# Layer-1 phase: row gathers for a later batch issued piece by piece between the expert subtractions on the Pool queue, with the slot copy on the Vector engine moved earlier

A Trainium2 kernel in raw Bass, reviewed for correctness before it was run.

## The reference

~~~python
import numpy as np
import jax
import jax.numpy as jnp
def _softmax(x, axis=-1):
    return jax.nn.softmax(x, axis=axis)
def _gelu(x):
    return jax.nn.gelu(x, approximate=True)
def _silu(x):
    return jax.nn.silu(x)
def _sigmoid(x):
    return jax.nn.sigmoid(x)
def _layernorm(x, axis=-1, eps=1e-05):
    m = jnp.mean(x, axis=axis, keepdims=True)
    v = jnp.var(x, axis=axis, keepdims=True)
    return (x - m) / jnp.sqrt(v + eps)
def _scatter_add(tgt, idx, src, axis=0):
    return tgt.at[idx].add(src)
def _segment_sum(src, seg, n):
    return jax.ops.segment_sum(src, seg, n)
kernel_name = 'mk_prb_d2_jaxref_r4_d173a2'
def setup_inputs(seed: int=0):
    np.random.seed(seed)
    _w = jnp.asarray
    def _L0_attn_setup():
        import jax, jax.numpy as jnp
        import numpy as np
        import math
        DIM = 256
        N_HEADS = 16
        HEAD_DIM = DIM // N_HEADS
        B, S = (2, 512)
        key = jax.random.key(seed)
        k_x, k_wqkv, k_bqkv, k_wout, k_bout = jax.random.split(key, 5)
        scale_in = 1.0 / math.sqrt(DIM)
        x = jax.random.normal(k_x, (B, S, DIM), dtype=jnp.float32)
        Wqkv = jax.random.uniform(k_wqkv, (N_HEADS, DIM, 3 * HEAD_DIM), dtype=jnp.float32, minval=-scale_in, maxval=scale_in)
        bqkv = jax.random.uniform(k_bqkv, (N_HEADS, 3 * HEAD_DIM), dtype=jnp.float32, minval=-scale_in, maxval=scale_in)
        Wout = jax.random.uniform(k_wout, (DIM, DIM), dtype=jnp.float32, minval=-scale_in, maxval=scale_in)
        bout = jax.random.uniform(k_bout, (DIM,), dtype=jnp.float32, minval=-scale_in, maxval=scale_in)
        return {'x': x, 'Wqkv': Wqkv, 'bqkv': bqkv, 'Wout': Wout, 'bout': bout}
    _L0_attn_in = _L0_attn_setup()
    def _L0_ffn_setup():
        import jax, jax.numpy as jnp
        import numpy as np
        from jax import lax
        D = 256
        H = 352
        E = 8
        K = 2
        ROUTER_SCALE = 1.0
        def _expert(x, w1, b1, w3, b3, w2, b2):
            h = jax.nn.silu((x @ w1 + b1) * (x @ w3 + b3))
            return h @ w2 + b2
        key = jax.random.key(seed)
        ks = jax.random.split(key, 16)
        s = 0.02
        inp = {'x': jax.random.normal(ks[0], (2, 512, D), dtype=jnp.float32), 'gate_w': jax.random.normal(ks[1], (E, D), dtype=jnp.float32) * s, 'gate_b': jax.random.normal(ks[2], (E,), dtype=jnp.float32) * s, 'w1': jax.random.normal(ks[3], (E, D, H), dtype=jnp.float32) * s, 'b1': jax.random.normal(ks[4], (E, H), dtype=jnp.float32) * s, 'w3': jax.random.normal(ks[5], (E, D, H), dtype=jnp.float32) * s, 'b3': jax.random.normal(ks[6], (E, H), dtype=jnp.float32) * s, 'w2': jax.random.normal(ks[7], (E, H, D), dtype=jnp.float32) * s, 'b2': jax.random.normal(ks[8], (E, D), dtype=jnp.float32) * s, 'sw1': jax.random.normal(ks[9], (D, H), dtype=jnp.float32) * s, 'sb1': jax.random.normal(ks[10], (H,), dtype=jnp.float32) * s, 'sw3': jax.random.normal(ks[11], (D, H), dtype=jnp.float32) * s, 'sb3': jax.random.normal(ks[12], (H,), dtype=jnp.float32) * s, 'sw2': jax.random.normal(ks[13], (H, D), dtype=jnp.float32) * s, 'sb2': jax.random.normal(ks[14], (D,), dtype=jnp.float32) * s}
        return inp
    _L0_ffn_in = _L0_ffn_setup()
    def _L1_attn_setup():
        import jax, jax.numpy as jnp
        import numpy as np
        B, S, D = (4, 2048, 256)
        N = 4
        K = D // N
        Z_BIAS_MIN, Z_BIAS_MAX = (-2.0, 2.0)
        def _binop(q_i, q_j):
            a_i, b_i = q_i
            a_j, b_j = q_j
            return (a_i * a_j, a_j * b_i + b_j)
        key = jax.random.key(seed)
        k0, k1, k2, k3 = jax.random.split(key, 4)
        scale = 1.0 / np.sqrt(D)
        x = jax.random.normal(k0, (B, S, D), jnp.float32)
        Wz = jax.random.normal(k1, (N, D, K), jnp.float32) * scale
        z_biases = jnp.asarray(np.linspace(Z_BIAS_MIN, Z_BIAS_MAX, N).astype(np.float32))
        bz = jnp.broadcast_to(z_biases[:, None], (N, K))
        Wh = jax.random.normal(k2, (N, D, K), jnp.float32) * scale
        bh = jnp.zeros((N, K), jnp.float32)
        Wg = jax.random.normal(k3, (D, D), jnp.float32) * scale
        bg = jnp.zeros((D,), jnp.float32)
        return {'x': x, 'Wz': Wz, 'bz': bz, 'Wh': Wh, 'bh': bh, 'Wg': Wg, 'bg': bg}
    _L1_attn_in = _L1_attn_setup()
    def _L1_ffn_setup():
        import jax, jax.numpy as jnp
        import numpy as np
        DIM = 256
        LATENT = 128
        INTER = 128
        SHARED = 1024
        E = 8
        TOPK = 2
        NGROUP = 2
        TOPKG = 1
        NORM_TOPK = True
        SCALE = 1.0
        B, S = (2, 256)
        def relu2(x):
            r = jnp.maximum(x, 0.0)
            return r * r
        key = jax.random.key(seed)
        ks = jax.random.split(key, 8)
        def w(k, shape, std=0.02):
            return jax.random.normal(k, shape, dtype=jnp.float32) * std
        return {'x': jax.random.normal(ks[0], (B, S, DIM), dtype=jnp.float32), 'gate': w(ks[1], (E, DIM)), 'corr_bias': jnp.zeros((E,), jnp.float32), 'w1': w(ks[2], (E, INTER, LATENT)), 'w2': w(ks[3], (E, LATENT, INTER)), 'fc1_w': w(ks[4], (LATENT, DIM)), 'fc2_w': w(ks[5], (DIM, LATENT)), 'up_w': w(ks[6], (SHARED, DIM)), 'down_w': w(ks[7], (DIM, SHARED))}
    _L1_ffn_in = _L1_ffn_setup()
    _d = {'L0_attn_x': _L0_attn_in['x'], 'L0_attn_Wqkv': _L0_attn_in['Wqkv'], 'L0_attn_bqkv': _L0_attn_in['bqkv'], 'L0_attn_Wout': _L0_attn_in['Wout'], 'L0_attn_bout': _L0_attn_in['bout'], 'L0_ffn_gate_w': _L0_ffn_in['gate_w'], 'L0_ffn_gate_b': _L0_ffn_in['gate_b'], 'L0_ffn_w1': _L0_ffn_in['w1'], 'L0_ffn_b1': _L0_ffn_in['b1'], 'L0_ffn_w3': _L0_ffn_in['w3'], 'L0_ffn_b3': _L0_ffn_in['b3'], 'L0_ffn_w2': _L0_ffn_in['w2'], 'L0_ffn_b2': _L0_ffn_in['b2'], 'L0_ffn_sw1': _L0_ffn_in['sw1'], 'L0_ffn_sb1': _L0_ffn_in['sb1'], 'L0_ffn_sw3': _L0_ffn_in['sw3'], 'L0_ffn_sb3': _L0_ffn_in['sb3'], 'L0_ffn_sw2': _L0_ffn_in['sw2'], 'L0_ffn_sb2': _L0_ffn_in['sb2'], 'L1_attn_Wz': _L1_attn_in['Wz'], 'L1_attn_bz': _L1_attn_in['bz'], 'L1_attn_Wh': _L1_attn_in['Wh'], 'L1_attn_bh': _L1_attn_in['bh'], 'L1_attn_Wg': _L1_attn_in['Wg'], 'L1_attn_bg': _L1_attn_in['bg'], 'L1_ffn_gate': _L1_ffn_in['gate'], 'L1_ffn_corr_bias': _L1_ffn_in['corr_bias'], 'L1_ffn_w1': _L1_ffn_in['w1'], 'L1_ffn_w2': _L1_ffn_in['w2'], 'L1_ffn_fc1_w': _L1_ffn_in['fc1_w'], 'L1_ffn_fc2_w': _L1_ffn_in['fc2_w'], 'L1_ffn_up_w': _L1_ffn_in['up_w'], 'L1_ffn_down_w': _L1_ffn_in['down_w']}
    _x0 = _d['L0_attn_x']
    _d['L0_attn_x'] = jax.random.normal(jax.random.fold_in(jax.random.key(seed), 1), (8, 512, 256), dtype=_x0.dtype)
    del _x0
    return _d
def reference(L0_attn_x, L0_attn_Wqkv, L0_attn_bqkv, L0_attn_Wout, L0_attn_bout, L0_ffn_gate_w, L0_ffn_gate_b, L0_ffn_w1, L0_ffn_b1, L0_ffn_w3, L0_ffn_b3, L0_ffn_w2, L0_ffn_b2, L0_ffn_sw1, L0_ffn_sb1, L0_ffn_sw3, L0_ffn_sb3, L0_ffn_sw2, L0_ffn_sb2, L1_attn_Wz, L1_attn_bz, L1_attn_Wh, L1_attn_bh, L1_attn_Wg, L1_attn_bg, L1_ffn_gate, L1_ffn_corr_bias, L1_ffn_w1, L1_ffn_w2, L1_ffn_fc1_w, L1_ffn_fc2_w, L1_ffn_up_w, L1_ffn_down_w):
    def _L0_attn_ref(x, Wqkv, bqkv, Wout, bout):
        import jax, jax.numpy as jnp
        import numpy as np
        import math
        DIM = 256
        N_HEADS = 16
        HEAD_DIM = DIM // N_HEADS
        B, S = (2, 512)
        b, s, d = x.shape
        qkv = jnp.einsum('bsd,hde->bhse', x, Wqkv) + bqkv[None, :, None, :]
        q, k, v = jnp.split(qkv, 3, axis=-1)
        score = jnp.einsum('bhsd,bhtd->bhst', q, k)
        causal = jnp.tril(jnp.ones((s, s), dtype=bool))
        score = jnp.where(causal[None, None], score, -jnp.inf)
        attn = jax.nn.softmax(score / jnp.sqrt(jnp.asarray(HEAD_DIM, x.dtype)), axis=-1)
        y = jnp.einsum('bhst,bhtd->bhsd', attn, v)
        y = jnp.transpose(y, (0, 2, 1, 3)).reshape(b, s, d)
        out = y @ Wout + bout
        return out
    def _L0_ffn_ref(x, gate_w, gate_b, w1, b1, w3, b3, w2, b2, sw1, sb1, sw3, sb3, sw2, sb2):
        import jax, jax.numpy as jnp
        import numpy as np
        from jax import lax
        D = 256
        H = 352
        E = 8
        K = 2
        ROUTER_SCALE = 1.0
        def _expert(x, w1, b1, w3, b3, w2, b2):
            h = jax.nn.silu((x @ w1 + b1) * (x @ w3 + b3))
            return h @ w2 + b2
        shape = x.shape
        xf = x.reshape(-1, D)
        T = xf.shape[0]
        scores = jax.nn.softmax(xf @ gate_w.T, axis=-1)
        biased = scores + gate_b
        _, idx = lax.top_k(biased, K)
        w = jnp.take_along_axis(scores, idx, axis=-1) * ROUTER_SCALE
        rw = jnp.zeros((T, E), dtype=xf.dtype).at[jnp.arange(T)[:, None], idx].add(w)
        h = jax.nn.silu((jnp.einsum('td,edh->teh', xf, w1) + b1) * (jnp.einsum('td,edh->teh', xf, w3) + b3))
        oe = jnp.einsum('teh,ehd->ted', h, w2) + b2
        y = jnp.einsum('te,ted->td', rw, oe)
        z = _expert(xf, sw1, sb1, sw3, sb3, sw2, sb2)
        return (y + z).reshape(shape)
    def _L1_attn_ref(x, Wz, bz, Wh, bh, Wg, bg):
        import jax, jax.numpy as jnp
        import numpy as np
        B, S, D = (4, 2048, 256)
        N = 4
        K = D // N
        Z_BIAS_MIN, Z_BIAS_MAX = (-2.0, 2.0)
        def _binop(q_i, q_j):
            a_i, b_i = q_i
            a_j, b_j = q_j
            return (a_i * a_j, a_j * b_i + b_j)
        b_, s_, d_ = x.shape
        z = jax.nn.sigmoid(jnp.einsum('bsd,ndk->bsnk', x, Wz) + bz)
        h_tilde = jnp.einsum('bsd,ndk->bsnk', x, Wh) + bh
        a = (1.0 - z).reshape(b_, s_, d_)
        bb = (z * h_tilde).reshape(b_, s_, d_)
        _, h = jax.lax.associative_scan(_binop, (a, bb), axis=1)
        gate = jax.nn.sigmoid(jnp.einsum('bsd,de->bse', h, Wg) + bg)
        return gate * h
    def _L1_ffn_ref(x, gate, corr_bias, w1, w2, fc1_w, fc2_w, up_w, down_w):
        import jax, jax.numpy as jnp
        import numpy as np
        DIM = 256
        LATENT = 128
        INTER = 128
        SHARED = 1024
        E = 8
        TOPK = 2
        NGROUP = 2
        TOPKG = 1
        NORM_TOPK = True
        SCALE = 1.0
        B, S = (2, 256)
        def relu2(x):
            r = jnp.maximum(x, 0.0)
            return r * r
        Bv, Sv, D = x.shape
        xf = x.reshape(-1, D)
        N = xf.shape[0]
        scores = jax.nn.sigmoid(xf.astype(jnp.float32) @ gate.T)
        sfc = scores + corr_bias
        gs = E // NGROUP
        if NGROUP > 1:
            group_scores = jax.lax.top_k(sfc.reshape(N, NGROUP, gs), 2)[0].sum(-1)
            gidx = jax.lax.top_k(group_scores, TOPKG)[1]
            gmask = jnp.zeros((N, NGROUP), sfc.dtype).at[jnp.arange(N)[:, None], gidx].set(1.0)
            smask = jnp.repeat(gmask, gs, axis=1)
            sfc = jnp.where(smask > 0, sfc, 0.0)
        sel = jax.lax.top_k(sfc, TOPK)[1]
        top_scores = jnp.take_along_axis(scores, sel, axis=1)
        if NORM_TOPK:
            top_scores = top_scores / (top_scores.sum(-1, keepdims=True) + 1e-20)
        flat = sel.reshape(-1)
        perm = jnp.argsort(flat, stable=True)
        sorted_eid = flat[perm]
        scores_sorted = top_scores.reshape(-1)[perm]
        tok = perm // TOPK
        lat = xf @ fc1_w.T
        xs = lat[tok]
        out = jnp.zeros_like(xs)
        for e in range(E):
            he = relu2(xs @ w1[e].T) @ w2[e].T
            out = jnp.where((sorted_eid == e)[:, None], he, out)
        out = out * scores_sorted[:, None]
        comb = jnp.zeros((N, LATENT), out.dtype).at[tok].add(out)
        routed = comb @ fc2_w.T * SCALE
        shared = relu2(xf @ up_w.T) @ down_w.T
        return (routed + shared).reshape(Bv, Sv, D)
    x = L0_attn_x
    xn = _layernorm(x, axis=-1)
    x = x + _L0_attn_ref(xn, L0_attn_Wqkv, L0_attn_bqkv, L0_attn_Wout, L0_attn_bout) + _L0_ffn_ref(xn, L0_ffn_gate_w, L0_ffn_gate_b, L0_ffn_w1, L0_ffn_b1, L0_ffn_w3, L0_ffn_b3, L0_ffn_w2, L0_ffn_b2, L0_ffn_sw1, L0_ffn_sb1, L0_ffn_sw3, L0_ffn_sb3, L0_ffn_sw2, L0_ffn_sb2)
    xn = _layernorm(x, axis=-1)
    x = x + _L1_attn_ref(xn, L1_attn_Wz, L1_attn_bz, L1_attn_Wh, L1_attn_bh, L1_attn_Wg, L1_attn_bg) + _L1_ffn_ref(xn, L1_ffn_gate, L1_ffn_corr_bias, L1_ffn_w1, L1_ffn_w2, L1_ffn_fc1_w, L1_ffn_fc2_w, L1_ffn_up_w, L1_ffn_down_w)
    return x
_drawn_inputs = setup_inputs
def setup_inputs(seed=0):
    import zlib
    import numpy as np
    out = dict(_drawn_inputs(seed))
    spreads = {'L1_attn_bh': (0.0, 0.8), 'L1_attn_bg': (0.0, 2.0), 'L1_ffn_corr_bias': (0.0, 0.8)}
    factors = {'L0_ffn_gate_w': 8.0,
     'L0_ffn_gate_b': 8.0,
     'L0_ffn_w1': 8.0,
     'L0_ffn_b1': 8.0,
     'L0_ffn_w3': 8.0,
     'L0_ffn_b3': 8.0,
     'L0_ffn_w2': 8.0,
     'L0_ffn_b2': 8.0,
     'L0_ffn_sw1': 2.874,
     'L0_ffn_sb1': 8.0,
     'L0_ffn_sw3': 2.859,
     'L0_ffn_sb3': 8.0,
     'L0_ffn_sw2': 2.864,
     'L1_ffn_gate': 8.0,
     'L1_ffn_w1': 8.0,
     'L1_ffn_w2': 8.0,
     'L1_ffn_fc1_w': 8.0,
     'L1_ffn_fc2_w': 8.0,
     'L1_attn_Wz': 8.0,
     'L1_attn_bz': 8.0,
     'L1_attn_Wh': 8.0,
     'L1_attn_Wg': 8.0,
     'L1_ffn_up_w': 8.0,
     'L1_ffn_down_w': 8.0}
    for name, (base, spread) in spreads.items():
        noise = np.random.default_rng([zlib.crc32(name.encode()), seed]).standard_normal(out[name].shape)
        drawn = base * np.exp(spread * noise) if base else spread * noise
        out[name] = jnp.asarray(drawn.astype(out[name].dtype))
    for name, factor in factors.items():
        out[name] = (out[name] * factor).astype(out[name].dtype)
    return out
~~~

## The kernel before

This version passed the check below.

Parts that the change does not touch are left out, as marked.

~~~python
from contextlib import ExitStack
import concourse.bass as bass
from concourse import mybir
F32 = mybir.dt.float32
F16 = mybir.dt.float16
BF16 = mybir.dt.bfloat16
I32 = mybir.dt.int32
U32 = mybir.dt.uint32
ALU = mybir.AluOpType
ACT = mybir.ActivationFunctionType
AX = mybir.AxisListType
P = 128
NB, S, D = 8, 512, 256
T = NB * S
DC = D // P
TT = S // P
NH, HD = 16, 16
E = 8
EPS = 1e-5
H0 = 352
HT = [(0, 128), (128, 128), (256, 96)]
ETOK = 256
NX = E + 1
SHARED_TILES = T // ETOK
MIN_TILES = 2
USED_TILES = SHARED_TILES + 2 * T // ETOK
MAX_TILES = USED_TILES + MIN_TILES * E
MOST_TILES = T // ETOK
ROUTED_TILES = MAX_TILES - SHARED_TILES
FETCHED_AHEAD = 4
SLOTS = (MAX_TILES + FETCHED_AHEAD) * ETOK
TAIL_TILES = 5
TURNED = 3
HEAD_TILES = SHARED_TILES - TAIL_TILES
ROUTED_SLOTS = SLOTS + (TAIL_TILES - SHARED_TILES) * ETOK
PLACES = 2 * T // P
TAIL_PLACES = ETOK // P
PLACED_BY_DVE = 64
PLACED_A_TILE = 8
HALF = ETOK // P
HEAD, TURN, ROUTED = "head", "turn", "routed"
LAT, INTER, UP = 128, 128, 1024
ACT_SQUARES = (0, 2, 4, 6)
POOL_LOWS = (4, 5, 6, 7)
EB = 4
RB = 4
RW = 2
RING = (("gate", "lat", "z0", "h0", "z1", "h1", "u0", "u1", "u2", "wT", "u3", "u4", "u5", "u6", "u7") + ("g0", "g1")
        + tuple(f"e{e}" for e in range(8)) + ("x0", "x1"))
STK, AUG = 96, 97
GH = 4
NG = NH // GH
GROUPS = NB * NG
LEAD = 2
WARM = (18, 8)
FIRST_UNITS = 5
A_UNITS = (((0, 1, 2, 3), 0), ((0, 1), 1), ((2, 3), 1), ((0,), 2), ((1,), 2), ((2,), 2), ((3,), 2),
           ((0,), 3), ((1,), 3), ((2,), 3), ((3,), 3))
AU = len(A_UNITS)
U = 3
P_COLS = ((0, 4 * P), (4 * P, 7 * P), (7 * P, 10 * P))
PCOLS = 10 * P
P_OFF = (0, 4 * P, 8 * P, 7 * P)
VW = 32
MASKED = -1e30
AT_X_T, AT_Q, AT_K, AT_OUT_T, AT_PROJ, AT_V, AT_LOGITS = (1, 3), (7, 27), (9, 30), (14, 17), (21, 25), (33, 37), 39
AT_STATS, AT_RSTD, AT_NORM, AT_XB = (21, 22), 24, (28, 29, 30, 31), 33
AT_SCORES, AT_CHOICE, AT_WEIGHTS, AT_RANK_SUMS, AT_RANKS = (4, 6), (7, 8), 10, 12, (15, 16, 18, 19, 20, 24)
AT_MAX = {0: (0, 1), 1: (2, 3)}
AT_SHARED = (3, 5, 8, 10)
AT_LAST_T, AT_NUMBERS, AT_SLOTS = 40, 14, (26, 28, 30, 32)
AT_VALUES, AT_COPY, AT_TURN, AT_DIVIDE = {5: (0, 3), 8: (1, 2)}, 11, 1, 2
class Carried:
    def __init__(self, nc, ctx):
        def sb(name, shape, dt=F32):
            return ctx.enter_context(nc.sbuf_tensor(name, shape, dt))
        self.bank = [ctx.enter_context(nc.psum_tensor(f"bank{i}", [P, 512], F32)) for i in range(8)]
# ... lines 78 to 118 left out
def turned_tile(t, tile):
    return t[tile]
def is_int(i, n):
    return isinstance(i, int) and i == n
class Signal:
    def __init__(self, nc, ctx, name, per_step):
        self.sem = ctx.enter_context(nc.semaphore(name))
        self.per = per_step
    def at(self, step, n=None):
        v = step * self.per + (self.per if n is None else n)
        return max(v, 0) if isinstance(v, int) else v
# ... lines 130 to 136 left out
def mix_phase(nc, x, w, dram, consts, route, carried):
    with ExitStack() as ctx:
        def sb(name, shape, dt=F32):
            return ctx.enter_context(nc.sbuf_tensor(name, shape, dt))
# ... lines 141 to 451 left out
        def _(act):
# ... lines 453 to 548 left out
            def first_bias(m):
                M = HT[m][1]
# ... lines 551 to 558 left out
        def _(dve):
# ... lines 560 to 701 left out
            def found(n, ins):
                ins.then_inc(slots.sem, 1)
                dve.wait_ge(slots.sem, n)
            def find_slots(part):
                if part == 0:
# ... lines 707 to 736 left out
            def first_gated(m):
                M = HT[m][1]
# ... lines 739 to 1041 left out
def constants(nc, ctx, w, carried):
    def sb(name, shape, dt=F32):
        return ctx.enter_context(nc.sbuf_tensor(name, shape, dt))
# ... lines 1045 to 1048 left out
    with ExitStack() as own:
        made = own.enter_context(nc.semaphore("const_made"))
        zeros = own.enter_context(nc.sbuf_tensor("zeros", [P, TT, P], F32))
        onesf = own.enter_context(nc.sbuf_tensor("onesf", [P, P], F32))
# ... lines 1053 to 1075 left out
class Front:
    def __init__(self, nc, ctx, carried):
        def sb(name, shape, dt=F32):
            return ctx.enter_context(nc.sbuf_tensor(name, shape, dt))
# ... lines 1080 to 1109 left out
def experts_phase(nc, w, dram, consts, route, packed, front, carried):
    identf, bounds, pos, tokens = consts["identf"], route["bounds"], route["pos"], route["tokens"]
    pack_hi, pack_lo = packed
    HM = len(HT)
    with ExitStack() as ctx:
        def sb(name, shape, dt=F32):
            return ctx.enter_context(nc.sbuf_tensor(name, shape, dt))
# ... lines 1117 to 1169 left out
        def over_experts(eng, prologue, new_expert, tile, after_first, last, table, tail):
# ... lines 1171 to 1180 left out
            last(0, 0, HEAD_TILES - 2)
            eng.wait_ge(slots.sem, slots.at(0))
            with eng.Fori(0, E // 2) as half:
                for k in range(2):
# ... lines 1185 to 1205 left out
        def _(sp):
# ... lines 1207 to 1240 left out
            def store(i, to, at):
                sp.wait_ge(y_ready.sem, y_ready.at(i))
                sp.dma_start(to[bass.ds(at * ETOK, ETOK), :].rearrange("(t p) d -> p t d", p=P), y[:, :, :]).then_inc(y_stored.sem, 16)
            def load_pack(n):
                if not is_int(n, 0):
                    sp.wait_ge(pack_loaded.sem, pack_loaded.at(n - 1))
                cols = bass.ds(n * PACK_PART, PACK_PART)
                sp.dma_start(pack32[:, cols], w["pack"][:, cols]).then_inc(pack_loaded.sem, 16)
            def tile(i, u, before, stage, to_split=None):
                if stage == ROUTED:
                    store(i, dram["y_routed"], i - HEAD_TILES)
                    return
                if stage not in (HEAD, TURN):
# ... lines 1254 to 1260 left out
                load_turned(i + 3, i + 3 + (i + 3) // HEAD_TILES, i)
                if is_int(i, 1):
                    sp.wait_ge(b_loaded.sem, b_loaded.at(0))
                    load_biases(1, 1)
                    load_weights(1, 1)
                if is_int(i, 5):
                    sp.wait_ge(e_loaded.sem, e_loaded.at(0))
                    load_weights(2, 0)
                if before is not None:
                    store(i - 1, dram["y"], i - 1)
                    if i + 1 < HEAD_TILES - 1:
                        load_x1(i + 1, i + 1)
                if is_int(i, HEAD_TILES - 1):
                    load_pack(PACK_PARTS - 1)
            def last(e, u, first):
                if is_int(e, 0):
                    store(HEAD_TILES - 1, dram["y"], HEAD_TILES - 1)
                    sp.wait_ge(carried.x1_stored.sem, carried.x1_stored.at(NB - 1))
# ... lines 1279 to 1287 left out
            over_experts(sp, prologue, new_expert, tile, lambda e, u, first: None, last, lambda: None, lambda i, u: None)
            sp.nop(nofuse=True)
        @block.gpsimd
        def _(pool):
            def fetch(n, u, ahead):
                if ahead is None:
                    pool.wait_ge(rows_moved.sem, rows_moved.at(n - 2))
                    pool.nop(nofuse=True)
                pool.tensor_copy(token_now[:, u, :], tokens[:, bass.ds(n * HALF, HALF)]).then_inc(token_now_s.sem, 1)
                pool.wait_ge(token_now_s.sem, token_now_s.at(n))
                pool.nop(nofuse=True)
                for half in range(HALF):
                    pool.indirect_dma_start(fetched[:, u, half, :], None, dram["xn"],
                                            bass.IndirectOffsetOnAxis(token_now[:, u, half:half + 1], 0)).then_inc(gathered[u].sem, 16)
            def move(n, u, pair):
                pool.wait_ge(gathered[u].sem, gathered[u].at(pair))
                pool.wait_ge(gT_psum.sem, gT_psum.at(n))
                pool.nop(nofuse=True)
                pool.tensor_copy(xg[:, :, :], fetched[:, u, :, :]).then_inc(rows_moved.sem, 1)
            pool.memset(pos[:, T // P:T // P + TT, :], 0).then_inc(made.sem, 1)
# ... lines 1308 to 1328 left out
            for u in range(2):
                pool.wait_ge(gathered[u].sem, gathered[u].at(pairs))
            pool.nop(nofuse=True)
            pool.wait_ge(front.slot_s.sem, front.slot_s.at(0))
            pool.wait_ge(y_stored.sem, y_stored.at(end + (HEAD_TILES - 1)))
            pool.nop(nofuse=True)
            for t in range(TT):
                for k in range(2):
                    pool.indirect_dma_start(front.rows_k[:, t, k, :], None, dram["y_routed"],
                                            bass.IndirectOffsetOnAxis(front.slot[:, t, k:k + 1], 0)).then_inc(front.gathered[t].sem, 16)
            pool.wait_ge(front.dve_ln.sem, front.dve_ln.at(0))
            pool.tensor_tensor(front.var_eps[:, :], front.mv[:, :, 1], consts["eps_col"][:, 0:TT], ALU.add).then_inc(front.rstd_s.sem, 1)
# ... lines 1341 to 1346 left out
        def _(act):
# ... lines 1348 to 1359 left out
            def new_expert(e, u):
                if not is_int(e, 0):
                    act.wait_ge(b_loaded.sem, b_loaded.at(e))
            def bias1(i, bias, m):
                M = HT[m][1]
                act.wait_ge(gu_psum.sem, gu_psum.at(i, m + 1))
                act.activation(a1[0:M, m, :], bank[m][0:M, 0:ETOK], ACT.Identity, bias=bias[0:M, m:m + 1]).then_inc(a1_s.sem, 1)
            def hidden(i, m):
                M = HT[m][1]
# ... lines 1369 to 1372 left out
            def pack_part(n):
                cols = bass.ds(n * PACK_PART, PACK_PART)
                act.wait_ge(pack_loaded.sem, pack_loaded.at(n))
                act.activation(pack_hi[:, cols], pack32[:, cols], ACT.Copy).then_inc(pack_hi_s.sem, 1)
            def tile(i, u, before, stage, to_split=None):
                bias = carried.bias[:, :] if stage in (HEAD, TURN) else b13[:, u, :]
                if not is_int(i, 0):
                    bias1(i, bias, 0)
                bias1(i, bias, 1)
# ... lines 1382 to 1388 left out
                for m in range(HM):
                    hidden(i, m)
                if stage in (HEAD, TURN) and not is_int(i, 0):
                    pack_part(i - 1)
                elif stage in range(2):
# ... lines 1394 to 1412 left out
        def _(dve):
# ... lines 1414 to 1428 left out
            def gated(i, bias, m):
                M = HT[m][1]
# ... lines 1431 to 1434 left out
            def hidden_lo(i, m):
                M = HT[m][1]
                dve.wait_ge(h_hi_s.sem, h_hi_s.at(i, m + 1))
                dve.tensor_tensor(h_lo[0:M, m, :], h32[0:M, m, :], h_hi[0:M, m, :], ALU.subtract).then_inc(h_lo_s.sem, 1)
            def new_expert(e, u):
                if not is_int(e, 0):
                    dve.wait_ge(b_loaded.sem, b_loaded.at(e))
            def total_y(i, added):
# ... lines 1443 to 1457 left out
            def tile(i, u, before, stage, to_split=None):
                bias = carried.bias[:, :] if stage in (HEAD, TURN) else b13[:, u, :]
                if not is_int(i, 0):
                    gated(i, bias, 0)
                gated(i, bias, 1)
# ... lines 1463 to 1471 left out
                if stage == HEAD and i < PLACED_BY_DVE // PLACED_A_TILE:
                    place(i)
                if stage in (HEAD, TURN) and not is_int(i, 0):
                    pack_part(i - 1)
                elif stage in range(2):
# ... lines 1477 to 1484 left out
            def pack_part(n):
                cols = bass.ds(n * PACK_PART, PACK_PART)
                dve.wait_ge(pack_hi_s.sem, pack_hi_s.at(n))
                dve.tensor_tensor(pack_lo[:, cols], pack32[:, cols], pack_hi[:, cols], ALU.subtract)
# ... lines 1489 to 1492 left out
            def first_slots(b):
                tiles = bass.ds(b * TT, TT)
                dve.tensor_copy(front.slot[:, :, :], pos[:, tiles, :]).then_inc(front.slot_s.sem, 1)
                dve.tensor_copy(front.wk[:, :, :], route["weights"][:, tiles, :]).then_inc(front.slot_s.sem, 1)
            def first_sums(t):
                dve.wait_ge(front.slot_s.sem, front.slot_s.at(0))
                dve.wait_ge(front.x2_base.sem, front.x2_base.at(0))
                dve.wait_ge(front.gathered[t].sem, front.gathered[t].at(0))
                for k in range(2):
                    if k:
                        dve.wait_ge(row_sum.sem, row_sum.at(t, 1))
                    dve.scalar_tensor_tensor(front.x2[:, 0, t, :], front.rows_k[:, t, k, :], front.wk[:, t, k:k + 1], front.x2[:, 0, t, :],
                                             ALU.mult, ALU.add).then_inc(row_sum.sem, 1)
                dve.wait_ge(row_sum.sem, row_sum.at(t, 2))
                dve.bn_stats(front.stats[:, t, :], front.x2[:, 0, t, :]).then_inc(row_sum.sem, 1)
            def first_statistics():
                dve.wait_ge(row_sum.sem, row_sum.at(TT - 1))
                dve.nop(nofuse=True).then_inc(front.x2_sum.sem, 2)
                for t in range(TT):
                    ins = dve.bn_aggr(front.mv[:, t, :], front.stats[:, t, :])
# ... lines 1513 to 1533 left out
        def _(pe):
# ... lines 1535 to 1561 left out
            def tile(i, u, before, stage, to_split=None):
# ... lines 1563 to 1565 left out
                else:
                    pe.wait_ge(turned_loaded[n % TURNED].sem, turned_loaded[n % TURNED].at(n // TURNED))
                if not is_int(i, 0):
                    gate_up(i, u, 0, n)
                    gate_up(i, u, 1, n)
# ... lines 1571 to 1585 left out
            def new_expert(e, u):
                if is_int(e, 0):
                    pe.nop(nofuse=True).then_inc(gT_psum.sem, 1)
                    return
                pe.wait_ge(e_lo.sem, e_lo.at(e - 1, DC))
                pe.nop(nofuse=True)
            def table():
                n = ROUTED_SLOTS // P
# ... lines 1594 to 1604 left out
            def after_first(e, u, first):
                if not is_int(e, 0):
                    pe.wait_ge(e_lo.sem, e_lo.at(e - 1))
                    pe.nop(nofuse=True)
            over_experts(pe, lambda: None, new_expert, tile, after_first, lambda e, u, first: None, table, out)
PACK = {}
# ... lines 1611 to 1615 left out
PACK_PARTS = HEAD_TILES + 1
PACK_PART = -(-_at // PACK_PARTS)
PACKED = PACK_PARTS * PACK_PART
BZ, BH, BG = 0, DC, 2 * DC
def layer1_phase(nc, w, dram, consts, route, packed, front, carried, out):
    w_hi, w_lo = packed
    with ExitStack() as ctx:
        def sb(name, shape, dt=F32):
            return ctx.enter_context(nc.sbuf_tensor(name, shape, dt))
# ... lines 1625 to 1630 left out
        NU = UP // P
# ... lines 1632 to 1634 left out
        minus_half, nothing, minus_mean, shift = front.minus_half, front.nothing, front.minus_mean, front.shift
        rows_k, slot, wk, x2 = front.rows_k, front.slot, front.wk, front.x2
        stats, mv, var_eps, rstd, xn = front.stats, front.mv, front.var_eps, front.rstd, front.xn
        xT_hi, xT_lo = front.xT_hi, front.xT_lo
# ... lines 1639 to 1670 left out
        def ring(use):
            return bank[RING.index(use) % 3]
        slot_s, x2_base, x2_sum = front.slot_s, front.x2_base, front.x2_sum
        gathered = sig("rows_gathered", 16 * TT * 2)
        dve_ln, rstd_s, xn_ready = front.dve_ln, front.rstd_s, front.xn_ready
        xT_psum, xT_hi_s, xT_lo_s = front.xT_psum, front.xT_hi_s, front.xT_lo_s
# ... lines 1677 to 1720 left out
        def rows(t, b):
            return t[bass.ds(b * S, S), :].rearrange("(t p) d -> p t d", p=P)
        def pipeline(eng, step, tail):
            step(0, 0, False, True)
            with eng.Fori(0, NB // 2 - 1) as i:
                for u in (1, 0):
                    step(2 * i + 2 - u, u, True, True)
            step(NB - 1, 1, True, False)
            tail(NB - 1, 1)
        def wait_up_square(eng, b, n):
# ... lines 1731 to 1736 left out
                eng.wait_ge(lo_pool_s.sem, lo_pool_s.at(b, POOL_LOWS.index(n) + 1))
            else:
                eng.wait_ge(lo_dve_s.sem, lo_dve_s.at(b, n + 1 - sum(k < n for k in POOL_LOWS)))
        def wait_up_read(eng, b, n):
            if n in ACT_SQUARES:
                eng.wait_ge(r_s.sem, r_s.at(b, n + 1))
            else:
                eng.wait_ge(sq_dve_s.sem, sq_dve_s.at(b, n + 1 - sum(k < n for k in ACT_SQUARES)))
        block = ctx.enter_context(nc.Block())
        @block.sync
        def _(sp):
            sp.dma_start(bias[:, :], w["bias"]).then_inc(loaded.sem, 16)
            sp.dma_start(corr[:, :], w["corr"].partition_broadcast(P)).then_inc(loaded.sem, 16)
            sp.dma_start(neg_bz[:, :], w["bias"][:, BZ:BZ + DC]).then_inc(loaded.sem, 16)
            def next_rows(b, u):
                sp.wait_ge(x2_sum.sem, x2_sum.at(b - 1, 1))
                sp.nop(nofuse=True)
                sp.dma_start(base[:, :, :], rows(dram["y"], b)).then_inc(x2_base.sem, 16)
            def store(b, u):
                sp.wait_ge(y_ready.sem, y_ready.at(b))
                sp.dma_start(rows(out, b), y[:, :, :]).then_inc(y_stored.sem, 16)
            def step(b, u, before, more):
                if more:
                    next_rows(b + 1, 1 - u)
                sp.wait_ge(wT_s.sem, wT_s.at(b))
                sp.dma_start(dram["wT"], wT[:, :]).then_inc(wT_stored.sem, 16)
                sp.wait_ge(wT_stored.sem, wT_stored.at(b))
                sp.nop(nofuse=True)
                sp.wait_ge(rw_s.sem, rw_s.at(b, 0))
                sp.dma_start(w_bc[:, :, :], dram["wT"].partition_broadcast(P)).then_inc(w_bc_loaded.sem, 16)
                if before:
                    store(b - 1, 1 - u)
            end = sp.value_load(route["bounds"][0:1, E:E + 1], min_val=MIN_TILES, max_val=ROUTED_TILES)
            sp.wait_ge(front.tile_stored.sem, front.tile_stored.at(end + (SHARED_TILES - 1)))
            sp.nop(nofuse=True)
            pipeline(sp, step, store)
            sp.wait_ge(y_stored.sem, y_stored.at(NB - 1))
        @block.gpsimd
        def _(pool):
            def gather(b):
                pool.wait_ge(x2_sum.sem, x2_sum.at(b, 0))
                pool.wait_ge(slot_s.sem, slot_s.at(b))
                pool.nop(nofuse=True)
                for t in range(TT):
                    for k in range(2):
                        pool.indirect_dma_start(rows_k[:, t, k, :], None, dram["y_routed"],
                                                bass.IndirectOffsetOnAxis(slot[:, t, k:k + 1], 0)).then_inc(gathered.sem, 16)
            def inverse_std(b):
                pool.wait_ge(dve_ln.sem, dve_ln.at(b))
                pool.wait_ge(xn_ready.sem, xn_ready.at(b - 1))
                pool.tensor_tensor(var_eps[:, :], mv[:, :, 1], consts["eps_col"][:, 0:TT], ALU.add).then_inc(rstd_s.sem, 1)
                pool.tensor_tensor(minus_mean[:, :], nothing[:, :], mv[:, :, 0], ALU.subtract).then_inc(rstd_s.sem, 1)
                pool.wait_ge(rstd_s.sem, rstd_s.at(b, 2))
                pool.tensor_tensor(rstd[:, :], var_eps[:, :], minus_half[:, :], ALU.pow).then_inc(rstd_s.sem, 1)
                pool.wait_ge(rstd_s.sem, rstd_s.at(b, 3))
                pool.tensor_tensor(shift[:, :], minus_mean[:, :], rstd[:, :], ALU.mult).then_inc(rstd_s.sem, 1)
            def up_low(b, n):
                pool.wait_ge(up_hi_s.sem, up_hi_s.at(b, n + 1))
                pool.tensor_tensor(up_lo[:, n, :], up_sq[:, n, :], up_hi[:, n, :], ALU.subtract).then_inc(lo_pool_s.sem, 1)
            def step(b, u, before, more):
                if more:
                    gather(b + 1)
                for n in POOL_LOWS:
                    up_low(b, n)
                if more:
                    inverse_std(b + 1)
                for e in range(E):
                    pool.wait_ge(he_hi_s.sem, he_hi_s.at(b, e + 1))
                    pool.tensor_tensor(he_lo[:, e, :], he_sq[:, e % EB, :], he_hi[:, e, :], ALU.subtract).then_inc(he_lo_s.sem, 1)
            pipeline(pool, step, lambda b, u: None)
        @block.scalar
        def _(act):
            act.wait_ge(loaded.sem, loaded.at(0))
            act.wait_ge(neg_bz_s.sem, 1)
            def normalise(b, u):
                act.wait_ge(rstd_s.sem, rstd_s.at(b))
                for t in range(TT):
                    ins = act.activation(xn[:, t, :], x2[:, u, t, :], ACT.Identity, bias=shift[:, t:t + 1], scale=rstd[:, t:t + 1])
                ins.then_inc(xn_ready.sem, 1)
            def x_high(b):
                for c in range(DC):
                    act.wait_ge(xT_psum.sem, xT_psum.at(b, c + 1))
                    act.wait_ge(u_psum.sem, u_psum.at(b - 1, NU))
                    act.activation(xT_hi[:, c, :], ring(f"x{c}")[:, :], ACT.Copy).then_inc(xT_hi_s.sem, 1)
            def sigmoids(b, c):
                act.wait_ge(z_psum.sem, z_psum.at(b, c + 1))
                act.activation(zs[:, c, :], ring(f"z{c}")[:, :], ACT.Sigmoid, bias=bias[:, BZ + c:BZ + c + 1]).then_inc(zs_s.sem, 1)
                act.activation(keep[:, c, :], ring(f"z{c}")[:, :], ACT.Sigmoid, bias=neg_bz[:, c:c + 1],
                               scale=-1.0).then_inc(keep_s.sem, 1)
            def relu(b, n):
                act.wait_ge(u_psum.sem, u_psum.at(b, n + 1))
                if n >= RB:
                    wait_up_square(act, b, n - RB)
                else:
                    wait_up_square(act, b - 1, NU - RB + n)
                act.activation(r[:, n % RB, :], ring(f"u{n}")[:, :], ACT.Relu).then_inc(r_s.sem, 1)
            def square(b, n):
                act.wait_ge(r_s.sem, r_s.at(b, n + 1))
                wait_up_low(act, b - 1, n)
                act.activation(up_sq[:, n, :], r[:, n % RB, :], ACT.Square).then_inc(sq_act_s.sem, 1)
            def up_high(b, n):
                wait_up_square(act, b, n)
                act.wait_ge(d_psum.sem, d_psum.at(b - 1, n + 1))
                act.activation(up_hi[:, n, :], up_sq[:, n, :], ACT.Copy).then_inc(up_hi_s.sem, 1)
            def step(b, u, before, more):
                act.wait_ge(lg_psum.sem, lg_psum.at(b))
                act.activation(sc[:, :, :], ring("gate")[:, 0:TT * E].rearrange("p (t e) -> p t e", e=E),
                               ACT.Sigmoid).then_inc(sc_s.sem, 1)
                act.wait_ge(lat_psum.sem, lat_psum.at(b))
# ... lines 1846 to 1871 left out
                for c in range(DC):
# ... lines 1873 to 1875 left out
                    up_high(b, 6 + c)
                if more:
                    normalise(b + 1, 1 - u)
                for e in range(E):
                    act.wait_ge(he_sq_s.sem, he_sq_s.at(b, e + 1))
                    act.wait_ge(comb_psum.sem, comb_psum.at(b - 1, e + 1))
                    act.activation(he_hi[:, e, :], he_sq[:, e % EB, :], ACT.Copy).then_inc(he_hi_s.sem, 1)
                if more:
                    x_high(b + 1)
                for c in range(DC):
# ... lines 1886 to 1889 left out
                act.activation(comb_hi[:, :], comb_bank[:, :], ACT.Copy).then_inc(comb_hi_s.sem, 1)
            pipeline(act, step, lambda b, u: None)
        @block.vector
        def _(dve):
            dve.wait_ge(loaded.sem, loaded.at(0))
            dve.tensor_scalar(neg_bz[:, :], neg_bz[:, :], -1.0, None, ALU.mult).then_inc(neg_bz_s.sem, 1)
            def slots(b):
                tiles = bass.ds(b * TT, TT)
                dve.wait_ge(gathered.sem, gathered.at(b - 1, 0))
                dve.wait_ge(x2_sum.sem, x2_sum.at(b, 0))
                dve.tensor_copy(slot[:, :, :], route["pos"][:, tiles, :]).then_inc(slot_s.sem, 1)
                dve.tensor_copy(wk[:, :, :], route["weights"][:, tiles, :]).then_inc(slot_s.sem, 1)
            def sums(b, u, k):
                if k == 0:
                    dve.wait_ge(slot_s.sem, slot_s.at(b))
                    dve.wait_ge(x2_base.sem, x2_base.at(b))
                    if not is_int(b, 1):
                        dve.wait_ge(y_ready.sem, y_ready.at(b - 2))
                    dve.wait_ge(gathered.sem, gathered.at(b - 1))
                else:
                    dve.wait_ge(x2_sum.sem, x2_sum.at(b, 1))
                for t in range(TT):
                    ins = dve.scalar_tensor_tensor(x2[:, u, t, :], rows_k[:, t, k, :], wk[:, t, k:k + 1], (x2[:, u, t, :] if k else base[:, t, :]),
                                                   ALU.mult, ALU.add)
                ins.then_inc(x2_sum.sem, 1)
            def statistics(b, u):
                dve.wait_ge(x2_sum.sem, x2_sum.at(b))
                dve.wait_ge(rstd_s.sem, rstd_s.at(b - 1))
                for t in range(TT):
                    ins = dve.bn_stats(stats[:, t, :], x2[:, u, t, :])
                ins.then_inc(dve_ln.sem, 1)
                dve.wait_ge(dve_ln.sem, dve_ln.at(b, 1))
                dve.nop(nofuse=True)
                for t in range(TT):
                    ins = dve.bn_aggr(mv[:, t, :], stats[:, t, :])
# ... lines 1925 to 1944 left out
            def router_choice(b):
                dve.nop(nofuse=True)
                for t in range(TT):
                    ins = dve.max(top[:, t, :], sfc[:, t, :])
                done(b, 7, ins)
                dve.nop(nofuse=True)
                for t in range(TT):
                    ins = dve.max_index(topi[:, t, :], top[:, t, :], sfc[:, t, :])
# ... lines 1953 to 1982 left out
                if e >= RW:
                    dve.wait_ge(he_sq_s.sem, he_sq_s.at(b, e - RW + 1))
                else:
                    dve.wait_ge(he_sq_s.sem, he_sq_s.at(b - 1, E - RW + e + 1))
                if e == 0:
                    dve.wait_ge(w_bc_loaded.sem, w_bc_loaded.at(b))
                dve.scalar_tensor_tensor(rw[:, e % RW, :], ring(f"e{e}")[:, :], 0.0, w_bc[:, e, :], ALU.max,
                                         ALU.mult).then_inc(rw_s.sem, 1)
            def routed_square(b, e):
                dve.wait_ge(rw_s.sem, rw_s.at(b, e + 1))
                if e >= EB:
                    dve.wait_ge(he_lo_s.sem, he_lo_s.at(b, e - EB + 1))
                else:
                    dve.wait_ge(he_lo_s.sem, he_lo_s.at(b - 1, E - EB + e + 1))
                dve.scalar_tensor_tensor(he_sq[:, e % EB, :], ring(f"e{e}")[:, :], 0.0, rw[:, e % RW, :], ALU.max,
                                         ALU.mult).then_inc(he_sq_s.sem, 1)
            def total_y(b, u):
                dve.wait_ge(y_stored.sem, y_stored.at(b, 0))
                for t in range(TT):
                    dve.wait_ge(out_psum.sem, out_psum.at(b, t + 1))
                    dve.tensor_tensor(y[:, t, :], out_bank[t][:, 0:D], x2[:, u, t, :], ALU.add).then_inc(y_ready.sem, 1)
            def step(b, u, before, more):
                router_groups(b)
                dve.wait_ge(lat_hi_s.sem, lat_hi_s.at(b))
                dve.tensor_tensor(lat_lo[:, :], ring("lat")[:, :], lat_hi[:, :], ALU.subtract).then_inc(lat_lo_s.sem, 1)
                router_choice(b)
                inject_h(b, 0)
                router_weights(b)
                inject_h(b, 1)
                if before:
                    total_y(b - 1, 1 - u)
                if more:
                    sums(b + 1, 1 - u, 0)
                up_square(b, 1)
                scan(b, 0)
                up_square(b, 3)
                scan(b, 1)
                if more:
                    sums(b + 1, 1 - u, 1)
                for c in range(DC):
                    dve.wait_ge(hT_hi_s.sem, hT_hi_s.at(b, c + 1))
                    dve.tensor_tensor(hT_lo[:, c, :], hT[:, c, :], hT_hi[:, c, :], ALU.subtract).then_inc(hT_lo_s.sem, 1)
                up_square(b, 5)
                for n in range(2):
                    up_low(b, n)
                up_square(b, 7)
                up_low(b, 2)
                if more:
                    statistics(b + 1, 1 - u)
                routed(b, 0)
                for e in range(E):
                    if e + 1 < E:
                        routed(b, e + 1)
                    routed_square(b, e)
                    if e == 0:
                        up_low(b, 3)
                if more:
                    slots(b + 2)
                for c in range(DC):
                    dve.wait_ge(gs_s.sem, gs_s.at(b, c + 1))
                    dve.tensor_tensor(gs[:, c, :], gs[:, c, :], hT[:, c, :], ALU.mult).then_inc(gh_s.sem, 1)
                if more:
                    x_low(b + 1)
                for c in range(DC):
                    dve.wait_ge(gh_hi_s.sem, gh_hi_s.at(b, c + 1))
                    dve.tensor_tensor(gh_lo[:, c, :], gs[:, c, :], gh_hi[:, c, :], ALU.subtract).then_inc(gh_lo_s.sem, 1)
                dve.wait_ge(comb_hi_s.sem, comb_hi_s.at(b))
                dve.tensor_tensor(comb_lo[:, :], comb_bank[:, :], comb_hi[:, :], ALU.subtract).then_inc(comb_lo_s.sem, 1)
            pipeline(dve, step, total_y)
        @block.tensor
        def _(pe):
            whole = slice(0, S)
            def transposes(b):
                pe.wait_ge(xn_ready.sem, xn_ready.at(b))
                for c in range(DC):
                    pe.wait_ge(he_sq_s.sem, he_sq_s.at(b - 1, E - 2 + c))
                    for t in range(TT):
                        mm = pe.transpose(ring(f"x{c}")[:, t * P:(t + 1) * P], xn[:, t, c * P:(c + 1) * P], identf[:, :])
                    mm.then_inc(xT_psum.sem, 1)
            def from_x(out, name, cols):
                return three_products(pe, out, lambda c: part(w_hi, name, c, cols), lambda c: part(w_lo, name, c, cols),
                                      lambda c: xT_hi[:, c, :], lambda c: xT_lo[:, c, :], range(DC))
            def up(b, n):
                if n == 0:
                    pe.wait_ge(inject_s.sem, inject_s.at(b, 1))
                elif n == 1:
                    pe.wait_ge(keep_s.sem, keep_s.at(b))
                elif n == 2:
                    pe.wait_ge(inject_s.sem, inject_s.at(b))
                elif n < 5:
                    wait_up_read(pe, b, n - 2)
                elif n == 5:
                    pe.wait_ge(wT_s.sem, wT_s.at(b))
                else:
                    wait_up_read(pe, b, n - 3)
                from_x(ring(f"u{n}")[:, :], "up", slice(n * P, (n + 1) * P)).then_inc(u_psum.sem, 1)
            def gate_of_h(b, c):
# ... lines 2080 to 2106 left out
            def combine(b, e):
# ... lines 2108 to 2110 left out
                three_products(pe, comb_bank[:, :], lambda e: part(w_hi, "w2", e, slice(0, LAT)),
                               lambda e: part(w_lo, "w2", e, slice(0, LAT)),
                               lambda e: he_hi[:, e, :], lambda e: he_lo[:, e, :], (e,),
                               first=e == 0, last=e == E - 1).then_inc(comb_psum.sem, 1)
            def step(b, u, before, more):
                pe.wait_ge(xT_lo_s.sem, xT_lo_s.at(b))
                if before:
# ... lines 2118 to 2157 left out
                down(b, 7)
                if more:
                    transposes(b + 1)
                for e in range(E):
# ... lines 2162 to 2169 left out
                for t in range(TT):
                    tok = slice(t * P, (t + 1) * P)
                    three_products(pe, out_bank[t][:, 0:D], lambda n: comb_hi[:, tok], lambda n: comb_lo[:, tok],
                                   lambda n: part(w_hi, "fc2", 0, slice(0, D)), lambda n: part(w_lo, "fc2", 0, slice(0, D)),
                                   (0,), first=False).then_inc(out_psum.sem, 1)
            pipeline(pe, step, lambda b, u: None)
_INS = ["x", "wqkv", "gate0", "wout", "bqk", "bv", "bout", "gate_b", "w13", "w2", "b13", "b2", "pack", "bias", "corr"]
def build(nc, ins, out):
    with ExitStack() as ctx:
        def sb(name, shape, dt=F32):
            return ctx.enter_context(nc.sbuf_tensor(name, shape, dt))
        carried = Carried(nc, ctx)
        consts = constants(nc, ctx, ins, carried)
        dram = {"x1": nc.dram_tensor("x1_dram", (T, D), F32).ap(),
                "xn": nc.dram_tensor("xn_dram", (T, D), F32).ap(),
                "xnT": nc.dram_tensor("xnT_dram", (T // ETOK, P, 2, DC, ETOK), F16).ap(),
                "qk_hi": nc.dram_tensor("qk_hi_dram", (2 * D, S), F16).ap(),
                "qk_lo": nc.dram_tensor("qk_lo_dram", (2 * D, S), F16).ap(),
                "y": nc.dram_tensor("y_dram", (T, D), F32).ap(),
                "y_routed": nc.dram_tensor("y_routed_dram", (ROUTED_TILES * ETOK, D), F32).ap(),
                "wT": nc.dram_tensor("wT_dram", (E, S), F32).ap()}
# ... lines 2191 to 2229 left out
def kernel(**inputs):
# ... lines 2231 to 2236 left out
    for name in _INS:
        a = np.ascontiguousarray(laid[name])
        arrays[f"in_{name}"] = a
        ins[name] = nc.dram_tensor(f"in_{name}", a.shape, mybir.dt.from_np(a.dtype), kind="ExternalInput").ap()
    out = nc.dram_tensor("out_0", (T, D), F32, kind="ExternalOutput").ap()
# ... lines 2242 to 2245 left out
~~~

## The change

The layer-1 loop gathers each batch's routed rows from `dram["y_routed"]` with eight indirect DMAs. The change issues them one step earlier and spreads them out: during step b the Pool queue issues one piece of batch b+2's gather after each of the eight `he_lo` subtractions. The Vector engine therefore copies the slots for b+2 as soon as `sums(b + 1, 1 - u, 1)` has used the old rows. Batch 1 is still gathered whole at the start of step 0, and a wait in the pipeline's tail drains the last gather before the phase ends.

~~~diff
--- before.py
+++ after.py
@@ -1772,16 +1772,17 @@
             pipeline(sp, step, store)
             sp.wait_ge(y_stored.sem, y_stored.at(NB - 1))
         @block.gpsimd
         def _(pool):
-            def gather(b):
-                pool.wait_ge(x2_sum.sem, x2_sum.at(b, 0))
-                pool.wait_ge(slot_s.sem, slot_s.at(b))
-                pool.nop(nofuse=True)
-                for t in range(TT):
-                    for k in range(2):
-                        pool.indirect_dma_start(rows_k[:, t, k, :], None, dram["y_routed"],
-                                                bass.IndirectOffsetOnAxis(slot[:, t, k:k + 1], 0)).then_inc(gathered.sem, 16)
+            def gather(b, pieces):
+                if 0 in pieces:
+                    pool.wait_ge(x2_sum.sem, x2_sum.at(b, 0))
+                    pool.wait_ge(slot_s.sem, slot_s.at(b))
+                    pool.nop(nofuse=True)
+                for n in pieces:
+                    t, k = n // 2, n % 2
+                    pool.indirect_dma_start(rows_k[:, t, k, :], None, dram["y_routed"],
+                                            bass.IndirectOffsetOnAxis(slot[:, t, k:k + 1], 0)).then_inc(gathered.sem, 16)
             def inverse_std(b):
                 pool.wait_ge(dve_ln.sem, dve_ln.at(b))
                 pool.wait_ge(xn_ready.sem, xn_ready.at(b - 1))
                 pool.tensor_tensor(var_eps[:, :], mv[:, :, 1], consts["eps_col"][:, 0:TT], ALU.add).then_inc(rstd_s.sem, 1)
@@ -1793,18 +1794,20 @@
             def up_low(b, n):
                 pool.wait_ge(up_hi_s.sem, up_hi_s.at(b, n + 1))
                 pool.tensor_tensor(up_lo[:, n, :], up_sq[:, n, :], up_hi[:, n, :], ALU.subtract).then_inc(lo_pool_s.sem, 1)
             def step(b, u, before, more):
-                if more:
-                    gather(b + 1)
+                if is_int(b, 0):
+                    gather(1, range(2 * TT))
                 for n in POOL_LOWS:
                     up_low(b, n)
                 if more:
                     inverse_std(b + 1)
                 for e in range(E):
                     pool.wait_ge(he_hi_s.sem, he_hi_s.at(b, e + 1))
                     pool.tensor_tensor(he_lo[:, e, :], he_sq[:, e % EB, :], he_hi[:, e, :], ALU.subtract).then_inc(he_lo_s.sem, 1)
-            pipeline(pool, step, lambda b, u: None)
+                    if more:
+                        gather(b + 2, (e,))
+            pipeline(pool, step, lambda b, u: pool.wait_ge(gathered.sem, gathered.at(NB)))
         @block.scalar
         def _(act):
             act.wait_ge(loaded.sem, loaded.at(0))
             act.wait_ge(neg_bz_s.sem, 1)
@@ -2018,8 +2021,9 @@
                 up_square(b, 3)
                 scan(b, 1)
                 if more:
                     sums(b + 1, 1 - u, 1)
+                    slots(b + 2)
                 for c in range(DC):
                     dve.wait_ge(hT_hi_s.sem, hT_hi_s.at(b, c + 1))
                     dve.tensor_tensor(hT_lo[:, c, :], hT[:, c, :], hT_hi[:, c, :], ALU.subtract).then_inc(hT_lo_s.sem, 1)
                 up_square(b, 5)
@@ -2035,10 +2039,8 @@
                         routed(b, e + 1)
                     routed_square(b, e)
                     if e == 0:
                         up_low(b, 3)
-                if more:
-                    slots(b + 2)
                 for c in range(DC):
                     dve.wait_ge(gs_s.sem, gs_s.at(b, c + 1))
                     dve.tensor_tensor(gs[:, c, :], gs[:, c, :], hT[:, c, :], ALU.mult).then_inc(gh_s.sem, 1)
                 if more:
~~~

## The check

The check is the build for the chip, then a run in the instruction-level simulator with its race detector on. The run must end, and the outputs must be finite and agree with the reference within bounds. The ways it can end:

A. it passes
B. a data race: two accesses to the same memory (SBUF, PSUM or DRAM) that nothing orders, a PSUM bank conflict among them
C. a semaphore race: a wait that different increments can meet, or an increment or clear that is not ordered with a wait and can change what the wait sees
D. deadlock or hang: instructions wait on each other for ever, whether the build finds the cycle, the simulator stops, or the run times out
E. NaN or inf turns up in an output or on the way
F. wrong values: finite, but they differ from the reference by more than the check allows
G. a read of memory that was never written or still holds another tile's data, or an access out of bounds
H. the build refuses the kernel: no space, an operand or instruction that the hardware rules do not allow, or a check of the builder such as low-precision accumulation
I. the chip stops the program with an error

## The review, before the run

**Trips.** `pipeline` runs step 0, then `Fori(0, NB // 2 - 1)` with two steps per trip (b = 1 to 6), then step 7 with `more` false, then `tail(NB - 1, 1)`. `is_int(b, 0)` holds only for the literal first step, so `gather(1, range(2 * TT))` runs once. `gather(b + 2, (e,))` runs for b = 0 to 6, giving batches 2 to 8.

**`rows_k`.**
- Writer: the gather of b+2. Its first piece waits for `x2_sum.at(b + 2, 0)` = 2(b+2).
- `x2_sum` gets 2 from the front and 2 per batch, so that value means both passes of `sums(b + 1)` have finished reading.
- Pieces 1 to 7 follow on the same queue behind that wait.
- Reader: `sums(b + 2)` waits for `gathered.at(b + 1)` = 128(b+2), the full count. Safe.

**`slot` and `wk`.**
- `slots(b + 2)` waits for `gathered.at(b + 1, 0)` = 128(b+1), so every DMA reading the old `slot` has landed.
- It also waits for `x2_sum.at(b + 2, 0)`, so the old `wk` has been read.
- The gather then waits for `slot_s.at(b + 2)`, after both copies. Safe at the new place.

**Shared semaphore `gathered`.** Eight DMAs increment it, but batch b+2's cannot start before `slots(b + 2)`, which follows the wait for batch b+1's full count. Two batches never mix their increments, so no wait is ambiguous.

**Cycles inside the loop.** In step b the Vector engine needs the gather of b+1, which Pool issued in step b−1 (or at the start of step 0). Pool's gather of b+2 needs `slots(b + 2)`, which comes before `routed` in the same Vector step. There is no cycle.

**The extra batch 8.** Step 6 runs `slots(8)` on the padded tiles of `pos`, which `pool.memset(pos[:, T // P:T // P + TT, :], 0)` sets to 0. `slots(8)` already ran before the change. The gather now really happens and reads row 0 of `y_routed`, which is in bounds and should be expert 0's first tile. No one reads the result. It does put a DMA in flight at the end, which is why the tail waits.

**The tail wait; least trusted.** The new tail is `pool.wait_ge(gathered.sem, gathered.at(NB))`.
- `gathered = sig("rows_gathered", 16 * TT * 2)` counts 128 per batch, and `at(step)` returns `step * per + per`.
- `gathered.at(8)` is therefore 8·128 + 128 = 1152.
- Increments: batches 1 to 8 are eight gathers of eight DMAs at 16 each, 8·128 = 1024.
- Batch 0 does not count here. It is gathered in the experts phase on `front.gathered[t]`, a different set of semaphores.
- The other uses confirm the offset: `sums(b)` waits for `gathered.at(b - 1)`, so batch 1 is step 0 and batch 8 is step 7. The drain value would be `gathered.at(NB - 1)` = 1024.

The semaphore stops at 1024 while Pool waits for 1152, and no other visible code increments it. The other engines can finish and SP can store every output, but Pool never leaves its block, so the run does not end.

**Other risks.** The change touches no PSUM bank, shape, dtype or arithmetic. The gathered bytes and the order of the sums are unchanged. An indirect DMA with a `slot[:, t, k:k + 1]` offset was already accepted by the build.

A 0.02, B 0.01, C 0.01, D 0.94, E 0.003, F 0.004, G 0.01, H 0.002, I 0.001
Forecast: D

## The result

The version deadlocked.

~~~text
DeadlockException: Deadlock detected!
simulate(): machine quiescent with 5 timeline(s) still parked — deadlock:
  core 0 I-15484: parked on SemWait { wait: SyncWait { sync_type: semaphore, id: 210, ant_name: Some("rows_gathered"), wait_mode: sem_ge_imm, wait_value: Some(1152), wait_reg: None }, receive_overhead_ns: 8 }
  core 0 I-15489: parked on SemWait { wait: SyncWait { sync_type: semaphore, id: 97, ant_name: Some("barrier_Pool_Activation_PE_DVE_SP_release"), wait_mode: sem_ge_imm, wait_value: Some(1), wait_reg: None }, receive_overhead_ns: 4 }
  core 0 I-15491: parked on SemWait { wait: SyncWait { sync_type: semaphore, id: 97, ant_name: Some("barrier_Pool_Activation_PE_DVE_SP_release"), wait_mode: sem_ge_imm, wait_value: Some(1), wait_reg: None }, receive_overhead_ns: 12 }
  core 0 I-15493: parked on SemWait { wait: SyncWait { sync_type: semaphore, id: 97, ant_name: Some("barrier_Pool_Activation_PE_DVE_SP_release"), wait_mode: sem_ge_imm, wait_value: Some(1), wait_reg: None }, receive_overhead_ns: 11 }
  core 0 I-15495: parked on SemWait { wait: SyncWait { sync_type: semaphore, id: 97, ant_name: Some("barrier_Pool_Activation_PE_DVE_SP_release"), wait_mode: sem_ge_imm, wait_value: Some(1), wait_reg: None }, receive_overhead_ns: 0 }
  The program has branches, so an instruction said to be still to come may never run.
  Core 0: PL is stuck at I-15484 (UnconditionalBranch, just after kernel.py:1806): rows_gathered (Sem210) is 1024 and must be >= 1152. Everything found on this core that adds to it has run; PL I-12417 (DMACopy, kernel.py:1783) is the last in program order.
  Core 0: ACT is stuck at I-15489 (EventSemaphore, just after kernel.py:1893): barrier_Pool_Activation_PE_DVE_SP_release (Sem97) is 0 and must be >= 1. PL I-15498 (EventSemaphore) would add 4, but comes 3 instructions after I-15484, where PL is stuck.
  Core 0: PE is stuck at I-15491 (EventSemaphore, just after kernel.py:135): barrier_Pool_Activation_PE_DVE_SP_release (Sem97) is 0 and must be >= 1. PL I-15498 (EventSemaphore) would add 4, but comes 3 instructions after I-15484, where PL is stuck.
  Core 0: DVE is stuck at I-15493 (EventSemaphore, just after kernel.py:2006): barrier_Pool_Activation_PE_DVE_SP_release (Sem97) is 0 and must be >= 1. PL I-15498 (EventSemaphore) would add 4, but comes 3 instructions after I-15484, where PL is stuck.
  Core 0: SP is stuck at I-15495 (EventSemaphore, just after kernel.py:1757): barrier_Pool_Activation_PE_DVE_SP_release (Sem97) is 0 and must be >= 1. PL I-15498 (EventSemaphore) would add 4, but comes 3 instructions after I-15484, where PL is stuck.
~~~

## The repair

A later version passed the same check. Against the failing version:

~~~diff
--- before.py
+++ after.py
@@ -1800,19 +1800,19 @@
                 for n in POOL_LOWS:
                     up_low(b, n)
                 if more:
                     inverse_std(b + 1)
                 for e in range(E):
                     pool.wait_ge(he_hi_s.sem, he_hi_s.at(b, e + 1))
                     pool.tensor_tensor(he_lo[:, e, :], he_sq[:, e % EB, :], he_hi[:, e, :], ALU.subtract).then_inc(he_lo_s.sem, 1)
                     if more:
                         gather(b + 2, (e,))
-            pipeline(pool, step, lambda b, u: pool.wait_ge(gathered.sem, gathered.at(NB)))
+            pipeline(pool, step, lambda b, u: pool.wait_ge(gathered.sem, gathered.at(NB - 1)))
         @block.scalar
         def _(act):
             act.wait_ge(loaded.sem, loaded.at(0))
             act.wait_ge(neg_bz_s.sem, 1)
             def normalise(b, u):
                 act.wait_ge(rstd_s.sem, rstd_s.at(b))
                 for t in range(TT):
                     ins = act.activation(xn[:, t, :], x2[:, u, t, :], ACT.Identity, bias=shift[:, t:t + 1], scale=rstd[:, t:t + 1])
                 ins.then_inc(xn_ready.sem, 1)
~~~

## Why

**The fault.** The new tail on the Pool queue waits for a count that the kernel never produces:

`pipeline(pool, step, lambda b, u: pool.wait_ge(gathered.sem, gathered.at(NB)))`

The semaphore is `gathered = sig("rows_gathered", 16 * TT * 2)`. With `TT` = 4 that is 128 per batch. `Signal.at(step)` returns `step * self.per + self.per`, so it counts from zero and gives the value after `step + 1` batches. `gathered.at(NB)` is 8·128 + 128 = 1152, nine batches' worth.

**The supply.** Only the indirect DMA in `gather` raises this semaphore.
- `gather(1, range(2 * TT))` sits under `is_int(b, 0)` and runs once, in the literal first step: 8 DMAs of 16, 128 in all.
- `gather(b + 2, (e,))` runs under `more`, for b = 0 to 6. Each step issues `E` = 8 pieces, 128 a step, for batches 2 to 8: 7·128 = 896.
- Step 7 has `more` false and gathers nothing.

The sum is 1024. Batch 0 is gathered in the experts phase on `front.gathered[t]`, which is a separate set of semaphores. The wait therefore asks for exactly one batch too many.

**How the message comes about.** In Pool's code order every increment comes first, inside the steps; the tail wait follows; the release of the barrier that ends the block comes last. Pool parks at the tail. The tool says `rows_gathered (Sem210) is 1024 and must be >= 1152`, and `Everything found on this core that adds to it has run`. The last adder in program order is at kernel.py:1783, the `indirect_dma_start` in `gather`.

The other four engines reach the end of the block and wait for `barrier_Pool_Activation_PE_DVE_SP_release`. Its increment, I-15498, comes 3 instructions after the one where Pool is stuck. They wait for Pool, and Pool waits for an increment that does not exist. This is not a cycle between engines: four of the five parked timelines are consequences.

**The repair.** One expression changes: `gathered.at(NB)` becomes `gathered.at(NB - 1)`, which is 7·128 + 128 = 1024. That is the full count of every gather issued, so the wait can be met and still drains the last one, batch 8's, before Pool leaves the block. It is a cure and does not merely silence the check.

The repair leaves alone the split of `gather` into pieces, the early whole gather of batch 1 and the move of `slots(b + 2)`. The repaired version passed with them in place, so they have nothing to do with the fault.

**Not settled.** Removing the tail wait altogether was not run, so nothing shows whether the check needs the drain. No timing is shown, so whether the spreading helps is open as well.

## On a chip

Yes: the semaphore tops out at 1024 in the instruction stream itself, so on a chip Pool would wait for ever and the execute would end in a timeout. This rests on the code's arithmetic and on the Trainium skill's page on debugging hangs, which names unsatisfiable semaphore waits as a kind of kernel hang; no chip run is shown.

## The review in hindsight

The review was right in letter and in cause. The deciding step was to put numbers on the newly added wait: `gathered.at(8)` as 1152, against eight gathers of eight DMAs at 16 each, 1024. The tool printed the same two values.

Two side checks made that step firm. It confirmed that batch 0's rows count on `front.gathered[t]` and not on this semaphore, which closes the most obvious way in which a ninth batch could have been supplied. It also read the offset off an existing use, `sums(b)` waiting for `gathered.at(b - 1)`, and so named the value `gathered.at(NB - 1)` that the repair uses.

It also cleared the moved `slots(b + 2)` and the piecewise gather as safe, and the repaired version passed with both unchanged. The prediction that Pool would stay in its block while the other engines finished matches the barrier waits in the message. No real flaw shows.

## What to carry to other kernels

When a change adds a final drain wait, compute the waited value and the total of all increments over every trip, and compare the two numbers. Check whether the helper's index counts from zero, whether the first unit of work was signalled on another semaphore, and whether an extra unit past the end is signalled as batch 8 is here, because all of these bear on the last valid index, which here is `NB - 1`. An existing wait on the same semaphore shows the offset in use. In a deadlock report with many parked engines, look first for the wait whose adders have all run; waits on the closing barrier may only follow from it.
